# A change to a kernel

A Trainium2 kernel in raw Bass. Each change is traced through the code before it is run; then its result is given, and at the end why.

## The inputs

From the reference program:

~~~python
kernel_name = 'mk_xattn_ffn_d2_seqx_r4_a936d3'
~~~

The reference program's inputs, by name, type and shape:

~~~text
x: float32 [8, 256, 512]
ctx_2048: float32 [8, 256, 512]
mask_Bx1x2048_fk1: float32 [8, 1, 512]
mask_BxSx4224_bf0: bool [8, 256, 1056]
L0_xattn_Wq: float32 [256, 256]
L0_xattn_bq: float32 [256]
L0_xattn_Wk: float32 [256, 256]
L0_xattn_bk: float32 [256]
L0_xattn_Wv: float32 [256, 256]
L0_xattn_bv: float32 [256]
L0_ffn_weight1: bfloat16 [1408, 512]
L0_ffn_weight2: bfloat16 [1408, 512]
L0_ffn_weight3: bfloat16 [512, 1408]
L1_xattn_wq: float32 [512, 512]
L1_xattn_wk: float32 [512, 512]
L1_xattn_wv: float32 [512, 512]
L1_xattn_wo: float32 [512, 512]
L1_ffn_w1: float32 [1408, 512]
L1_ffn_w2: float32 [1408, 512]
L1_ffn_w3: float32 [512, 1408]
~~~

## The kernel

This version passes the check below. Parts that the changes do not touch are left out, as marked.

~~~python
from contextlib import ExitStack
import concourse.bass as bass
from concourse import mybir
F32 = mybir.dt.float32
BF16 = mybir.dt.bfloat16
FP16 = mybir.dt.float16
ALU = mybir.AluOpType
ACT = mybir.ActivationFunctionType
AX = mybir.AxisListType
P = 128
B = 8
S = 256
D = 512
F = 1408
DK = D // P
SK = S // P
FK = F // P
HEADS = 16
HD = S // HEADS
G = 4
NG = HEADS // G
LN_EPS = 1e-5
NEG = 1.0e6
Q_PART = [0, 0, 0, 1, 1, 2]
K_PART = [0, 1, 2, 0, 1, 0]
MASK_ROW = len(Q_PART) * HD
MASK_ROWS = 9
MAX_ROW = MASK_ROW + MASK_ROWS
STACK = MAX_ROW + 3
LEVEL = [-1.0, -0.6953125, -0.5234375, -0.39453125, -0.28515625, -0.1845703125, -0.09130859375, 0.0,
         0.07958984375, 0.1611328125, 0.24609375, 0.337890625, 0.44140625, 0.5625, 0.72265625, 1.0]
FROM = [None, -0.84375, -0.60546875, -0.45703125, -0.337890625, -0.234375, -0.1376953125, -0.04541015625,
        0.0400390625, 0.12060546875, 0.2041015625, 0.29296875, 0.390625, 0.50390625, 0.64453125, 0.86328125]
QB = 64
BLOCKS = F * D // QB
BPP = BLOCKS // P
SP_P = 88
ROUND = 1.5 * 2.0 ** 23
XS = 1024.0
HS = 64.0
def wait(eng, sem, value):
    if isinstance(value, int) and value <= 0:
        return
    eng.wait_ge(sem, value)
class Carrier:
    def __init__(self, engine, junk):
        self.engine, self.junk, self.n = engine, junk, 0
    def __call__(self):
        self.n = self.n % (self.junk.shape[1] - 1) + 1
        self.engine.tensor_tensor(self.junk[:, self.n:self.n + 1], self.junk[:, 0:1], self.junk[:, 0:1], ALU.add)
class Chain:
    def __init__(self, eng, sem, base=0):
        self.eng, self.sem, self.base, self.n = eng, sem, base, 0
    def __call__(self, instruction):
        instruction.then_inc(self.sem, 1)
        self.n += 1
        self.eng.wait_ge(self.sem, self.base + self.n)
def make_tools(nc, ctx):
    def sb(name, shape, dt):
        return ctx.enter_context(nc.sbuf_tensor(name, shape, dt))
    def ps(name, shape, dt=F32):
        return ctx.enter_context(nc.psum_tensor(name, shape, dt))
    def sem(name):
        return ctx.enter_context(nc.semaphore(name))
    return sb, ps, sem
def weights_block(nc, keep, dram, A):
    with ExitStack() as ctx:
# ... lines 68 to 94 left out
        rowk = sb("rows_k", [B, MASK_ROWS + 3, D], BF16)
        pt = [ps(f"turned{i}", [P, 1024], BF16) for i in range(2)]
        pm = ps("sums", [P, 512])
        w_in = [sem(f"w_in{w}") for w in range(3)]
# ... lines 99 to 127 left out
        def blocks_of(flat, w):
            return flat[w].rearrange("(i p j) -> p i j", p=P, j=width[w] // QB)
        jobs = []
        for w in range(3):
            for k in range(width[w] // P):
                for i in range(0, tiles[w], 8):
                    jobs.append((w, k, i, min(8, tiles[w] - i)))
        def on_dve(n):
            return jobs[n][0] == 2 and n % 2 == 1
        def first_of(w):
            return [j[0] for j in jobs].index(w)
        with nc.Block() as block:
            @block.sync
# ... lines 141 to 161 left out
            def _(pool):
                nc.gpsimd.memset(keep["identf"][:], 0.0).then_inc(const_a, 1)
                nc.gpsimd.memset(keep["identb"][:], 0.0).then_inc(const_a, 1)
                nc.gpsimd.memset(ones[:], 1.0).then_inc(const_b, 1)
                pool.wait_ge(const_a, 2)
                for t in (keep["identf"], keep["identb"]):
                    nc.gpsimd.affine_select(out=t[:], in_=t[:], compare_op=ALU.not_equal, fill=1.0, base=0,
                                            pattern=[[-1, P]], channel_multiplier=1).then_inc(const_b, 1)
            @block.scalar
            def _(act):
                def absolute(w):
                    act.wait_ge(tern, w) if w else None
                    act.dma_start(wf[:].rearrange("p (k f) -> p k f", k=flt[w].shape[1]), flt[w]).then_inc(wf_in, 16)
                    act.wait_ge(wf_in, 16 * (w + 1))
                    nc.scalar.activation(keep["f0"][2][:].rearrange("p f d -> p (f d)"), wf[:], ACT.Abs,
                                         accum_out=asum[:, w:w + 1]).then_inc(abs_done, 1)
                absolute(0)
                for w in range(3):
                    if w < 2:
                        absolute(w + 1)
                    for n, (v, k, i, m) in enumerate(jobs):
                        if v == w and not on_dve(n):
                            act.wait_ge(turned, n + 1)
                            nc.scalar.activation(keep["f0"][w][:, k, P * i:P * (i + m)], pt[n % 2][:, 0:P * m],
                                                 ACT.Copy).then_inc(turned_act, 1)
            @block.tensor
            def _(pe):
                pe.wait_ge(const_b, 3)
                def total(w):
                    pe.wait_ge(abs_done, w + 1)
                    if w:
                        pe.wait_ge(scaled, w)
                    nc.tensor.matmul(pm[:, w:w + 1], ones[:], asum[:, w:w + 1],
                                     start=True, stop=True).then_inc(gamma_pe, 1)
                total(0)
                pe.wait_ge(sum_done, 1)
                nc.tensor.matmul(pm[0:SP_P, 8:11], ones[0:SP_P, 0:SP_P], psum_[:],
                                 start=True, stop=True).then_inc(mean_pe, 1)
                for n, (w, k, i, m) in enumerate(jobs):
                    if w < 2 and first_of(w) == n:
                        total(w + 1)
# ... lines 203 to 207 left out
                    for e in range(m):
                        last = nc.tensor.transpose(pt[n % 2][:, P * e:P * (e + 1)],
                                                   src[:, i + e, P * k:P * (k + 1)], keep["identb"][:])
                    last.then_inc(turned, 1)
            @block.vector
            def _(dve):
# ... lines 214 to 217 left out
                def parts(src, a, b, c):
                    step(nc.vector.tensor_copy(a, src))
                    step(nc.vector.tensor_tensor(mr[:], src, a, ALU.subtract))
                    step(nc.vector.tensor_copy(b, mr[:]))
                    step(nc.vector.tensor_tensor(c, mr[:], b, ALU.subtract))
# ... lines 223 to 235 left out
                def ternary(w):
                    dve.wait_ge(gamma_pe, w + 1)
                    step(nc.vector.tensor_scalar(thr[:, w:w + 1], pm[:, w:w + 1], 0.5 / (F * D), 0.5e-8,
                                                 ALU.mult, ALU.add))
                    step(nc.vector.tensor_scalar(nthr[:, w:w + 1], thr[:, w:w + 1], -1.0, None, ALU.mult))
                    step(nc.vector.tensor_scalar(tm[:], wf[:], nthr[:, w:w + 1], None, ALU.is_lt))
                    nc.vector.scalar_tensor_tensor(keep["f1"][w][:].rearrange("p k f -> p (k f)"), wf[:],
                                                   thr[:, w:w + 1], tm[:], ALU.is_gt, ALU.subtract).then_inc(tern, 1)
                    dve.wait_ge(tern, w + 1)
# ... lines 245 to 265 left out
                for w in range(3):
# ... lines 267 to 286 left out
                    if w < 2:
                        ternary(w + 1)
                    for n, (v, k, i, m) in enumerate(jobs):
                        if v == w and on_dve(n):
                            dve.wait_ge(turned, n + 1)
                            nc.vector.tensor_copy(keep["f0"][w][:, k, P * i:P * (i + m)],
                                                  pt[n % 2][:, 0:P * m]).then_inc(turned_dve, 1)
                dve.wait_ge(turned_dve, sum(map(on_dve, range(len(jobs)))))
def head_attention_block(nc, keep, dram, A):
    with ExitStack() as ctx:
# ... lines 297 to 331 left out
        U = sb("U", [P, D], F32)
        rs = sb("rs", [P, DK, G], F32)
        O = sb("O", [P, DK, S], F32)
# ... lines 335 to 338 left out
        names = ("w_in const_ln x_in  cx_in cx_read xr_in xr_read out_done out_store ln_stat ln_var ln_rstd ln_done "
                 "mrow_in mrow_read msrc_in mtgt_in q_pe q_act q_mul q_pool q_store v_pe v_dve vt_ready a_pe max_done "
                 "nm_a nmp_done nm_pe nm_act b_pe exp_done av_pe av_act t_pe t_a t_done o_pe bias dch plch vt_zero vcopy")
        s = {n: sem(n) for n in names.split()}
        q_out = [sem(f"q_out{i}") for i in range(2)]
        filled = [sem(f"filled{i}") for i in range(NG)]
# ... lines 345 to 350 left out
        FILL = 16 * 8
        LNCH = 3
        MISC = {
# ... lines 354 to 359 left out
        PROLOGUE = [("q", 0, 0), ("k", 0, 0), ("q", 1, 0), ("k", 1, 0), ("v", 0, 0), ("v", 1, 0), ("nm", 0, 0)]
        def emptied(job, b):
            kind, i, ahead = job
            n = b + ahead
            if kind in "qk":
                return s["q_act"], 4 * n + 2 * i + (kind == "k") + 1
            if kind == "v":
                return s["v_dve"], 2 * n + i + 1
            if kind == "t":
                return s["t_done"], 4 * n + i + 1
            if kind == "nm":
                return s["nm_act"], 4 * n + i + 1
            return s["out_done"], 2 * n + i + 2
        def present(job, first, last):
            return not (job[2] < 0 and first) and not (job[2] > 0 and last)
        steady = [j for k in sorted(MISC) for j in MISC[k]]
        def before(job, b, first, last):
            here = [j for j in steady if present(j, first, last)]
            at = here.index(job)
            if at:
                return here[at - 1], b
            return (PROLOGUE[-1], b) if first else (steady[-1], b - 1)
        def a_unit(eng_wait, g_of, half, unit):
            return 8 * half + unit
        block = ctx.enter_context(nc.Block())
        def over_sequences(eng, body):
            body(0, True, False, False)
            with eng.Fori(1, B - 2) as b:
                body(b, False, False, False)
            body(B - 2, False, False, True)
            body(B - 1, False, True, True)
        @block.sync
        def _(sp):
# ... lines 393 to 398 left out
            def load_x(b):
                wait(sp, s["ln_done"], 2 * b)
                sp.dma_start(xin[:], x_t[b]).then_inc(s["x_in"], 16)
            def load_ctx(b):
                wait(sp, s["v_pe"], 2 * b)
                sp.dma_start(cx[:], c_t[b]).then_inc(s["cx_in"], 16)
            def load_msrc(b):
                wait(sp, s["vt_ready"], 4 * b)
                sp.dma_start(msrc[:], m_col[b], allow_slow_non_contiguous=True).then_inc(s["msrc_in"], 16)
            def load_mrow(b):
                wait(sp, s["mrow_read"], 4 * b)
                sp.dma_start(mrow[:], m_row[b, 0].partition_broadcast(P)).then_inc(s["mrow_in"], 16)
            def store_parts(b, ot):
                for n, to in enumerate((dram["q"], dram["k"])):
                    sp.wait_ge(s["q_pool"], 4 * b + 2 * ot + n + 1)
                    sp.dma_start(to[b, :, P * ot:P * (ot + 1), :].rearrange("r p t -> p r t"),
                                 qp[n][:]).then_inc(q_out[n], 16)
# ... lines 416 to 445 left out
            load_mrow(1)
            def body(b, first, last, ending):
                if not first:
                    wait(sp, s["out_done"], 2 * b - 1)
                    sp.dma_start(xres[:], x_t[b - 1]).then_inc(s["xr_in"], 16)
                if not ending:
                    load_x(b + 2)
                if not last:
                    store_parts(b + 1, 0)
                    fill(b + 1, 0)
                if not first:
                    sp.wait_ge(s["t_done"], 4 * b)
                sp.dma_start(mtgt[:], m_col[b], allow_slow_non_contiguous=True).then_inc(s["mtgt_in"], 16)
                if not first:
                    sp.wait_ge(s["out_done"], 2 * b + 1)
                    sp.dma_start(x1_t[b - 1], xout[:]).then_inc(s["out_store"], 16)
                if not last:
                    store_parts(b + 1, 1)
                    fill(b + 1, 1)
                if not last:
                    fill(b + 1, 2)
                if not last:
                    load_msrc(b + 1)
                if not ending:
                    load_mrow(b + 2)
                    load_ctx(b + 2)
                if not last:
                    fill(b + 1, 3)
# ... lines 474 to 479 left out
        def _(pe):
            def misc(job, b, first, last):
                kind, i, ahead = job
                n = b + ahead
                prev, at = before(job, b, first, last)
                wait(pe, *emptied(prev, at))
                run(kind, i, n)
# ... lines 487 to 518 left out
                    for tt in range(DK):
                        x = nc.tensor.transpose(pM[:, P * tt:P * (tt + 1)], O[:, tt, P * i:P * (i + 1)],
                                                keep["identf"][:])
                    x.then_inc(s["o_pe"], 1)
            def row_scores(b, g, u):
                if u == 0:
                    pe.wait_ge(filled[g], FILL * (b + 1))
                wait(pe, s["max_done"], 64 * b + 16 * g + u - 3)
                j, tt = u // 4, u % 4
                nc.tensor.matmul(pA[tt][:], Qs[0:MAX_ROW, g, j, P * tt:P * (tt + 1)], Ks[0:MAX_ROW, g, j, :],
                                 start=True, stop=True).then_inc(s["a_pe"], 1)
            def column_scores(b, g, c, j):
                if c == 0 and j == 0:
                    pe.wait_ge(maxrow[g], 16 * (b + 1))
                wait(pe, s["exp_done"], 64 * b + 16 * g + 4 * c + j - 1)
                nc.tensor.matmul(pB[j % 2][:], Ks[:, g, j, P * c:P * (c + 1)], Qs[:, g, j, :],
                                 start=True, stop=True).then_inc(s["b_pe"], 1)
            def values(b, g, c):
                pe.wait_ge(s["exp_done"], 64 * b + 16 * g + 4 * c + 4)
                if c == 0:
                    wait(pe, s["av_act"], 4 * b + g)
                    pe.wait_ge(s["vt_ready"], 4 * b + g + 1)
                for j in range(G):
                    x = nc.tensor.matmul(pV[32 * j:32 * (j + 1), :], vt[:, g % 2, c, j, :], prob[:, c, j, :],
                                         start=(c == 0), stop=(c == DK - 1))
                x.then_inc(s["av_pe"], 1)
            pe.wait_ge(s["w_in"], 96)
            prev = None
            for job in PROLOGUE[:-1]:
                if prev:
                    wait(pe, *emptied(prev, 0))
                run(job[0], job[1], 0)
                prev = job
            for u in range(16):
                row_scores(0, 0, u)
            wait(pe, *emptied(prev, 0))
            run("nm", 0, 0)
            for u in range(8):
                row_scores(0, 1, u)
            def body(b, first, last, ending):
                for g in range(NG):
                    for c in range(DK):
                        ahead = g + 1 if c < 2 else g + 2
                        nb, ng = (b, ahead) if ahead < NG else (b + 1, ahead - NG)
                        u0 = 8 + 4 * c if c < 2 else 4 * (c - 2)
                        for j in range(G):
                            column_scores(b, g, c, j)
                            if not (last and ahead >= NG):
                                row_scores(nb, ng, u0 + j)
                        jobs = [x for x in MISC.get((g, c), []) if present(x, first, last)]
                        if jobs:
                            misc(jobs[0], b, first, last)
                        if c:
                            values(b, g, c - 1)
                        elif g:
                            values(b, g - 1, DK - 1)
                        elif not first:
                            values(b - 1, NG - 1, DK - 1)
                        for x in jobs[1:]:
                            misc(x, b, first, last)
            over_sequences(pe, body)
            values(B - 1, NG - 1, DK - 1)
            wait(pe, *emptied(("t", 2, 0), B - 1))
            run("t", 3, B - 1)
            wait(pe, *emptied(("t", 3, 0), B - 1))
            run("o", 0, B - 1)
            wait(pe, *emptied(("o", 0, 0), B - 1))
            run("o", 1, B - 1)
        @block.scalar
        def _(act):
            def q_evac(b, i):
                for n, name in enumerate("qk"):
                    act.wait_ge(s["q_pe"], 4 * b + 2 * i + n + 1)
                    if n == 0:
                        act.wait_ge(s["bias"], 1)
                    wait(act, s["q_pool"], 4 * b + 2 * i + n - 1)
                    nc.scalar.activation(qf[n][:], pM[:], ACT.Identity, bias=(bq4 if n == 0 else bk)[:, i:i + 1],
                                         scale=0.25 if n == 0 else 1.0).then_inc(s["q_act"], 1)
            def nm_evac(b, g):
                act.wait_ge(s["nm_pe"], 4 * b + g + 1)
                if g >= 2:
                    act.wait_ge(maxrow[g - 2], 16 * (b + 1))
                else:
                    wait(act, maxrow[g + 2], 16 * b)
                nc.scalar.activation(nrow[g % 2][:], pM[0:3 * G, :], ACT.Copy).then_inc(s["nm_act"], 1)
                act.wait_ge(s["nm_act"], 4 * b + g + 1)
                act.dma_start(Qs[MAX_ROW:MAX_ROW + 3, g, :, :], nrow[g % 2][:]).then_inc(maxrow[g], 16)
            def exps(b, g, c):
                for j in range(G):
                    act.wait_ge(s["b_pe"], 64 * b + 16 * g + 4 * c + j + 1)
                    if j == 0:
                        wait(act, s["av_pe"], 16 * b + 4 * (g - 1) + c + 1)
                    nc.scalar.activation(prob[:, c, j, :], pB[j % 2][:], ACT.Exp).then_inc(s["exp_done"], 1)
            def av_evac(b, g):
                act.wait_ge(s["av_pe"], 16 * b + 4 * g + 4)
                wait(act, s["t_pe"], 4 * b + g)
                nc.scalar.activation(U[:], pV[:], ACT.Copy).then_inc(s["av_act"], 1)
            q_evac(0, 0)
            q_evac(0, 1)
            nm_evac(0, 0)
            def body(b, first, last, ending):
                for g in range(NG):
                    for c in range(DK):
                        exps(b, g, c)
                        if c == 0:
                            if g < 2 and not last:
                                q_evac(b + 1, g)
                            if g:
                                av_evac(b, g - 1)
                            elif not first:
                                av_evac(b - 1, NG - 1)
                        if c == 2:
                            if g < NG - 1:
                                nm_evac(b, g + 1)
                            elif not last:
                                nm_evac(b + 1, 0)
            over_sequences(act, body)
            av_evac(B - 1, NG - 1)
        @block.gpsimd
        def _(pool):
            carry = Carrier(nc.gpsimd, pjunk)
            nc.gpsimd.memset(halfpow[:], -0.5)
            nc.gpsimd.memset(pjunk[:], 0.0).then_inc(s["const_ln"], 1)
            nc.gpsimd.memset(vt[:], 0.0).then_inc(s["vt_zero"], 1)
            pool.wait_ge(s["vt_zero"], 1)
            nc.gpsimd.memset(vt[:, :, :, :, HD:HD + 1], 1.0).then_inc(s["vt_zero"], 1)
            pool.wait_ge(s["vt_zero"], 2)
            pool.wait_ge(s["const_ln"], 1)
            def ln_pow(b):
                pool.wait_ge(s["ln_var"], b + 1)
                wait(pool, s["ln_done"], 2 * b)
                nc.gpsimd.tensor_tensor(rstd[:], mv[:, :, 1], halfpow[:], ALU.pow).then_inc(s["ln_rstd"], 1)
            def split(b, i):
                for n in range(2):
                    e = 4 * b + 2 * i + n
                    base = 4 * e
                    pool.wait_ge(s["q_act"], e + 1)
                    if i == 0 and n == 0:
                        pool.wait_ge(s["mrow_in"], 16 * (b + 1))
                    wait(pool, q_out[n], 16 * (2 * b + i))
                    wait(pool, s["q_pool"], e)
                    nc.gpsimd.tensor_tensor(qf[n][:], qf[n][:], mrow[:], ALU.mult).then_inc(s["mrow_read"], 1)
                    pool.wait_ge(s["mrow_read"], e + 1)
                    carry()
                    nc.gpsimd.tensor_scalar(qp[n][:, 0, :], qf[n][:], 1.0, 0.0, ALU.mult, ALU.add).then_inc(s["plch"], 1)
                    pool.wait_ge(s["plch"], 3 * e + 1)
                    nc.gpsimd.tensor_tensor(qr[:], qf[n][:], qp[n][:, 0, :], ALU.subtract).then_inc(s["plch"], 1)
                    pool.wait_ge(s["plch"], 3 * e + 2)
                    carry()
                    nc.gpsimd.tensor_scalar(qp[n][:, 1, :], qr[:], 1.0, 0.0, ALU.mult, ALU.add).then_inc(s["plch"], 1)
                    pool.wait_ge(s["plch"], 3 * e + 3)
                    nc.gpsimd.tensor_tensor(qp[n][:, 2, :], qr[:], qp[n][:, 1, :], ALU.subtract).then_inc(s["q_pool"], 1)
            def max_parts(b, g):
                e = 4 * b + g
                src = nmx[:, g % 2, :, :]
                pool.wait_ge(s["max_done"], 16 * (e + 1))
                wait(pool, s["nm_pe"], e)
                wait(pool, s["nmp_done"], e)
                carry()
                nc.gpsimd.tensor_scalar(nmp[:, 0], src, 1.0, 0.0, ALU.mult, ALU.add).then_inc(s["nm_a"], 1)
                pool.wait_ge(s["nm_a"], 3 * e + 1)
                nc.gpsimd.tensor_tensor(nmr[:], src, nmp[:, 0], ALU.subtract).then_inc(s["nm_a"], 1)
                pool.wait_ge(s["nm_a"], 3 * e + 2)
                carry()
                nc.gpsimd.tensor_scalar(nmp[:, 1], nmr[:], 1.0, 0.0, ALU.mult, ALU.add).then_inc(s["nm_a"], 1)
                pool.wait_ge(s["nm_a"], 3 * e + 3)
                nc.gpsimd.tensor_tensor(nmp[:, 2], nmr[:], nmp[:, 1], ALU.subtract).then_inc(s["nmp_done"], 1)
            def value_group(b, g):
                if g == 0:
                    pool.wait_ge(s["v_dve"], 2 * b + 2)
                    pool.wait_ge(s["msrc_in"], 16 * (b + 1))
                wait(pool, s["av_pe"], 16 * b + 4 * (g - 1))
                carry()
                for c in range(DK):
                    x = nc.gpsimd.tensor_scalar(vt[:, g % 2, c, :, 0:HD],
                                                vst[:, c, 4 * HD * g:4 * HD * (g + 1)].rearrange("p (j d) -> p j d", d=HD),
                                                msrc[:, c:c + 1], 1.0, ALU.mult, ALU.mult)
                    x.then_inc(s["vt_ready"] if c == DK - 1 else s["vcopy"], 1)
            ln_pow(0)
            split(0, 0)
            split(0, 1)
            value_group(0, 0)
            ln_pow(1)
            max_parts(0, 0)
            def body(b, first, last, ending):
                for g in range(NG):
                    if g < NG - 1:
                        value_group(b, g + 1)
                        max_parts(b, g + 1)
                    elif not last:
                        value_group(b + 1, 0)
                        max_parts(b + 1, 0)
                    if not last and g < 2:
                        split(b + 1, g)
                    if g == 2 and not ending:
                        ln_pow(b + 2)
            over_sequences(pool, body)
        @block.vector
        def _(dve):
            def ln_stats(b):
                dve.wait_ge(s["x_in"], 16 * (b + 1))
                for k in range(SK):
                    nc.vector.bn_stats(st[:, k, :], xin[:, k, :]).then_inc(s["ln_stat"], 1)
                for k in range(SK):
                    dve.wait_ge(s["ln_stat"], 4 * b + k + 1)
                    carry()
                    nc.vector.bn_aggr(mv[:, k, :], st[:, k, :]).then_inc(s["ln_stat"], 1)
                dve.wait_ge(s["ln_stat"], 4 * b + 4)
                nc.vector.tensor_scalar(mv[:, :, 1], mv[:, :, 1], LN_EPS, None, ALU.add).then_inc(s["ln_var"], 1)
            def ln_apply(b):
                dve.wait_ge(s["ln_rstd"], b + 1)
                wait(dve, s["q_pe"], 4 * b - 1)
                for k in range(SK):
                    nc.vector.tensor_scalar(tgt[:, k, :], xin[:, k, :], mv[:, k, 0:1], rstd[:, k:k + 1],
                                            ALU.subtract, ALU.mult).then_inc(s["ln_done"], 1)
            def maxima(b, g, u0, n):
                for u in range(u0, u0 + n):
                    dve.wait_ge(s["a_pe"], 64 * b + 16 * g + u + 1)
                    if u == 0:
                        wait(dve, s["nmp_done"], 4 * b + g - 1)
                    nc.vector.tensor_reduce(nmx[:, g % 2, u // 4, u % 4:u % 4 + 1], pA[u % 4][:], AX.X, ALU.max,
                                            negate=True).then_inc(s["max_done"], 1)
            def v_evac(b, i):
                dve.wait_ge(s["v_pe"], 2 * b + i + 1)
                if i == 0:
                    wait(dve, s["vt_ready"], 4 * b)
                for k in range(2):
                    x = nc.vector.tensor_tensor(vst[:, 2 * i + k, :], pM[:, S * k:S * (k + 1)], bv[:], ALU.add)
                    x.then_inc(s["v_dve"] if k else s["dch"], 1)
            def normalise(b, g):
                e = 4 * b + g
                dve.wait_ge(s["t_pe"], e + 1)
                if g == 0:
                    dve.wait_ge(s["mtgt_in"], 16 * (b + 1))
                t4 = pM[:].rearrange("p (t j c) -> p t j c", t=DK, c=32)
                nc.vector.reciprocal(rs[:], t4[:, :, :, HD]).then_inc(s["t_a"], 1)
                dve.wait_ge(s["t_a"], 2 * e + 1)
                nc.vector.tensor_tensor(rs[:], rs[:], mtgt[:].unsqueeze(2).broadcast_to([P, DK, G]),
                                        ALU.mult).then_inc(s["t_a"], 1)
# ... lines 758 to 763 left out
            def residual(b):
                dve.wait_ge(s["xr_in"], 16 * (b + 1))
                dve.wait_ge(s["out_store"], 16 * b + 16)
                for i in range(SK):
                    dve.wait_ge(s["o_pe"], 2 * b + i + 1)
                    nc.vector.tensor_tensor(xout[:, i, :], pM[:], xres[:, i, :], ALU.add).then_inc(s["out_done"], 1)
# ... lines 770 to 783 left out
            maxima(0, 1, 0, 8)
            def body(b, first, last, ending):
                for g in range(NG):
                    for c in range(DK):
                        ahead = g + 1 if c < 2 else g + 2
                        nb, ng = (b, ahead) if ahead < NG else (b + 1, ahead - NG)
                        if not (last and ahead >= NG):
                            maxima(nb, ng, 8 + 4 * c if c < 2 else 4 * (c - 2), 4)
                        if c == 1:
                            if g:
                                normalise(b, g - 1)
                            elif not first:
                                normalise(b - 1, NG - 1)
                        if g == 0 and c == 3 and not first:
                            residual(b - 1)
                        if g == 2 and c == 1 and not ending:
                            ln_stats(b + 2)
                        if g == 2 and c == 2 and not ending:
                            ln_apply(b + 2)
                        if g == 2 and c == 3 and not last:
                            v_evac(b + 1, 0)
                            v_evac(b + 1, 1)
# ... lines 806 to 808 left out
def dense_block(nc, keep, dram, A, out):
    with ExitStack() as ctx:
        sb, ps, sem = make_tools(nc, ctx)
        wat = {n: sb("w1" + n, [P, DK, D], F32) for n in ("q", "k", "v", "o")}
        halfpow = sb("halfpow2", [P, 2], F32)
        vjunk = sb("vjunk2", [P, 64], F32)
        x = sb("x_res", [P, 2, SK, D], F32)
        xn = sb("x_norm", [P, SK, D], F32)
        st = sb("stats", [P, SK, 6], F32)
        mv = sb("meanvar", [P, SK, 2], F32)
        rstd = sb("rstd2", [P, SK], F32)
        xh = sb("xh", [P, DK, S], FP16)
        xl = sb("xl", [P, DK, S], FP16)
        xt = sb("xt", [P, DK, S], F32)
        th = sb("th", [P, 2, S], F32)
        ga = sb("gate", [P, 2, S], F32)
        hv = sb("hv", [P, 2, S], F32)
        hid0 = sb("hid0", [P, 3, FK, S], BF16)
        hid1 = sb("hid1", [P, 2, FK, S], FP16)
        qt = sb("qt", [P, DK, S], F32)
        kt = sb("kt", [P, DK, S], F32)
        v = [sb(f"v{h}", [P, SK, D], F32) for h in range(2)]
        cn = [sb(f"cn{h}", [P, SK, D], F32) for h in range(2)]
        ct = [sb(f"ct{h}", [P, DK, S], F32) for h in range(2)]
        pr = [sb(f"pr{h}", [P, SK, D], F32) for h in range(2)]
        pT = sb("pT", [P, DK, S], F32)
        oT = sb("oT", [P, DK, S], F32)
        mx = sb("mx", [P, SK], F32)
        bias = sb("bias", [P, SK], F32)
        rsum = [sb(f"rsum{h}", [P, SK], F32) for h in range(2)]
        rinv = sb("rinv", [P, SK], F32)
        bank = [ps(f"double{i}", [P, 2, D]) for i in range(4)]
        w_in = sem("w_in2")
        const = sem("const2")
        x_in = [sem(f"x_in{h}") for h in range(2)]
        c_in = [sem(f"c_in{h}") for h in range(2)]
        x_out = [sem(f"x_out{h}") for h in range(2)]
        made = sem("made")
        act_did = sem("act_did")
        dve_did = sem("dve_did")
        ln_var = sem("ln_var2")
        ln_rstd = sem("ln_rstd2")
        ln_done = sem("ln_done2")
        chain = sem("dve_chain")
        chain_a = sem("act_chain")
        UPS = [(f, min(2, FK - f)) for f in range(0, FK, 2)]
        def ups(l, h):
            return [("up", l, h, n) for n in range(len(UPS))]
        JOBS = (ups(0, 0) + [("turn", 0, 1, 0), ("down", 0, 0, 0)] + ups(0, 1)
                + [("turn", 1, 0, 0), ("down", 0, 1, 0), ("q", 1, 0, 0), ("k", 1, 0, 0), ("v", 1, 0, 0), ("s", 1, 0, 0),
                   ("turn", 1, 1, 0), ("q", 1, 1, 0), ("k", 1, 1, 0), ("v", 1, 1, 0), ("s", 1, 1, 0),
                   ("pt", 1, 0, 0), ("av", 1, 0, 0), ("wo", 1, 0, 0), ("pt", 1, 1, 0), ("av", 1, 1, 0),
                   ("turn", 2, 0, 0), ("wo", 1, 1, 0)]
                + ups(2, 0) + [("turn", 2, 1, 0), ("down", 2, 0, 0)] + ups(2, 1)
                + [("turn", 0, 0, 0), ("down", 2, 1, 0)])
        N = len(JOBS)
        assert N % 4 == 0
        ACTS = {"up", "q", "k", "v", "s", "pt", "av", "turn"}
        DVES = {"up", "s", "down", "wo"}
        def acts(job):
            return job[0] in ACTS
        def dves(job):
            return job[0] in DVES or (job[0] == "turn" and job[1] != 1)
        A_PER = sum(acts(j) for j in JOBS)
        D_PER = sum(dves(j) for j in JOBS)
        def at(n):
            return N + n if n < 0 else n
        def made_at(it, n):
            return N * it + n + 2
        def act_at(it, n):
            return A_PER * it + sum(acts(j) for j in JOBS[:n + 1]) + 1
        def dve_at(it, n):
            return D_PER * it + sum(dves(j) for j in JOBS[:n + 1]) + 1
        def find(kind, l, h, i=0):
            return JOBS.index((kind, l, h, i))
        def turn_count(fn, it, l, h):
            n = find("turn", l, h)
            if (l, h) == (0, 0):
                return {"made": N * (it - 1) + n + 2 if not isinstance(it, int) or it else 1,
                        "act": A_PER * (it - 1) + sum(acts(j) for j in JOBS[:n + 1]) + 1 if not isinstance(it, int) or it else 1,
                        "dve": D_PER * (it - 1) + sum(dves(j) for j in JOBS[:n + 1]) + 1 if not isinstance(it, int) or it else 1}[fn]
            return {"made": made_at, "act": act_at, "dve": dve_at}[fn](it, n)
        def ln_index(it, l, h):
            return 6 * it + 2 * l + h
        def over_pairs(eng, body):
            body(0)
            with eng.Fori(1, B // 2) as it:
                body(it)
        x_src = dram["x1"].rearrange("b (k p) d -> b p k d", p=P)
        o_dst = out.rearrange("b (k p) d -> b p k d", p=P)
        c_src = A["ctx"].rearrange("b (k p) d -> b p k d", p=P)
        ct_src = A["ctxt"].rearrange("b (k p) t -> b p k t", p=P)
        block = ctx.enter_context(nc.Block())
        @block.sync
        def _(sp):
            for h in range(2):
                sp.dma_start(x[:, h], x_src[h]).then_inc(x_in[h], 16)
            for n in ("q", "k", "v", "o"):
                sp.dma_start(wat[n][:], A[f"a1w{n}t"].rearrange("(k p) e -> p k e", p=P)).then_inc(w_in, 16)
            def contexts(it, h):
                sp.dma_start(cn[h][:], c_src[2 * it + h]).then_inc(c_in[h], 16)
                sp.dma_start(ct[h][:], ct_src[2 * it + h]).then_inc(c_in[h], 16)
            def body(it, last=False):
                for h in range(2):
                    wait(sp, made, made_at(it, find("av", 1, h)) - N)
                    contexts(it, h)
                for h in range(2):
                    sp.wait_ge(dve_did, dve_at(it, find("down", 2, h)) - (last and h == 1))
                    sp.dma_start(o_dst[2 * it + h], x[:, h]).then_inc(x_out[h], 16)
                    sp.wait_ge(x_out[h], 16 * (it + 1))
                    if not last:
                        sp.dma_start(x[:, h], x_src[2 * it + 2 + h]).then_inc(x_in[h], 16)
# ... lines 921 to 925 left out
        def _(pe):
            def turned_by(n):
                job = JOBS[n]
                if job[0] in ("up", "down", "wo") or (job[0] == "turn" and job[1] != 1):
                    return "dve"
                return "act"
            def free(it, n):
                m = n - 4
                if m >= 0:
                    sem_, val = (dve_did, dve_at(it, m)) if turned_by(m) == "dve" else (act_did, act_at(it, m))
                else:
                    m += N
                    sem_, val = (dve_did, dve_at(it, m) - D_PER) if turned_by(m) == "dve" else (act_did, act_at(it, m) - A_PER)
                if isinstance(val, int) and val <= 1:
                    return
                pe.wait_ge(sem_, val)
            def turn(it, l, h, ps_, ln_no):
                pe.wait_ge(ln_done, ln_no)
                for k in range(DK):
                    for t in range(SK):
                        c = (k % 2) * S + t * P
                        y = nc.tensor.transpose(ps_[:, k // 2, c:c + P], xn[:, t, P * k:P * (k + 1)], keep["identf"][:])
                return y
            def product(it, job, ps_):
                kind, l, h, i = job
                if kind == "up":
                    if i == 0:
                        pe.wait_ge(dve_did, turn_count("dve", it, l, h))
                    w = keep["f0"] if l == 0 else keep["f1"]
                    f0, m = UPS[i]
                    for e in range(m):
                        for n in range(2):
                            for k in range(DK):
                                for part in (xh, xl):
                                    y = nc.tensor.matmul(ps_[:, e, S * n:S * (n + 1)], w[n][:, k, P * (f0 + e):P * (f0 + e + 1)],
                                                         part[:, k, :], start=(k == 0 and part is xh),
                                                         stop=(k == DK - 1 and part is xl))
                    return y
                if kind == "down":
                    w = (keep["f0"] if l == 0 else keep["f1"])[2]
                    hid, parts = (hid0, 3) if l == 0 else (hid1, 2)
                    for f in range(FK):
                        if f % 2 == 0:
                            pe.wait_ge(dve_did, dve_at(it, find("up", l, h, f // 2)))
                        for r in range(parts):
                            for t in range(SK):
                                y = nc.tensor.matmul(ps_[:, t, :], hid[:, r, f, P * t:P * (t + 1)], w[:, f, :],
                                                     start=(f == 0 and r == 0), stop=(f == FK - 1 and r == parts - 1))
                    return y
                if kind in "qk":
                    if kind == "q":
                        pe.wait_ge(act_did, turn_count("act", it, 1, h))
                        if isinstance(it, int) and it == 0 and h == 0:
                            pe.wait_ge(w_in, 64)
                    for e in range(DK):
                        for k in range(DK):
                            y = nc.tensor.matmul(ps_[:, e // 2, (e % 2) * S:(e % 2 + 1) * S],
                                                 wat[kind][:, k, P * e:P * (e + 1)], xt[:, k, :],
                                                 start=(k == 0), stop=(k == DK - 1))
                    return y
                if kind == "v":
                    for t in range(SK):
                        for k in range(DK):
                            y = nc.tensor.matmul(ps_[:, t, :], xt[:, k, P * t:P * (t + 1)], wat["v"][:, k, :],
                                                 start=(k == 0), stop=(k == DK - 1))
                    return y
                if kind == "s":
                    pe.wait_ge(act_did, act_at(it, find("k", 1, h)))
                    pe.wait_ge(c_in[h], 32 * (it + 1))
                    for t in range(SK):
                        for n, keys in enumerate((ct[h], kt)):
                            for k in range(DK):
                                y = nc.tensor.matmul(ps_[:, t, S * n:S * (n + 1)], qt[:, k, P * t:P * (t + 1)], keys[:, k, :],
                                                     start=(k == 0), stop=(k == DK - 1))
                    return y
                if kind == "pt":
                    pe.wait_ge(act_did, act_at(it, find("s", 1, h)))
                    for k in range(DK):
                        for t in range(SK):
                            c = (k % 2) * S + t * P
                            y = nc.tensor.transpose(ps_[:, k // 2, c:c + P], pr[h][:, t, P * k:P * (k + 1)],
                                                    keep["identf"][:])
                    return y
                if kind == "av":
                    pe.wait_ge(act_did, act_at(it, find("pt", 1, h)))
                    for e in range(DK):
                        for k in range(DK):
                            val = cn[h] if k < SK else v[h]
                            y = nc.tensor.matmul(ps_[:, e // 2, (e % 2) * S:(e % 2 + 1) * S],
                                                 val[:, k % SK, P * e:P * (e + 1)], pT[:, k, :],
                                                 start=(k == 0), stop=(k == DK - 1))
                    return y
                pe.wait_ge(act_did, act_at(it, find("av", 1, h)))
                for t in range(SK):
                    for k in range(DK):
                        y = nc.tensor.matmul(ps_[:, t, :], oT[:, k, P * t:P * (t + 1)], wat["o"][:, k, :],
                                             start=(k == 0), stop=(k == DK - 1))
                return y
            turn(0, 0, 0, bank[(N - 2) % 4], 2).then_inc(made, 1)
            def body(it, last=False):
                for n, job in enumerate(JOBS):
                    if last and job == ("turn", 0, 0, 0):
                        continue
                    free(it, n)
                    if job[0] == "turn":
                        idx = ln_index(it, job[1], job[2]) + (6 if job[1:3] == (0, 0) else 0)
                        y = turn(it, job[1], job[2], bank[n % 4], 2 * idx + 2)
                    else:
                        y = product(it, job, bank[n % 4])
                    y.then_inc(made, 1)
            body(0)
            with pe.Fori(1, B // 2 - 1) as it:
                body(it)
            body(B // 2 - 1, True)
        @block.scalar
        def _(act):
            def part(it, n, job, count):
# ... lines 1043 to 1045 left out
                flat = src[:].rearrange("p a b -> p (a b)")
                if kind == "turn":
                    if l == 1:
                        wait(act, made, made_at(it, find("v", 1, 1)) - N if h == 0 else made_at(it, find("v", 1, 0)))
                        y = nc.scalar.activation(xt[:].rearrange("p k t -> p (k t)"), flat, ACT.Copy)
                    else:
                        y = nc.scalar.activation(xh[:].rearrange("p k t -> p (k t)"), flat, ACT.Copy, scale=XS)
                elif kind == "up":
                    m = UPS[i][1]
                    wait(act, dve_did, dve_at(it, n) - 1)
                    y = nc.scalar.activation(th[:, 0:m, :], src[:, 0:m, 0:S], ACT.Tanh, scale=0.5 / XS)
                elif kind in ("q", "k", "v", "pt", "av"):
                    dst = {"q": qt, "k": kt, "v": v[h], "pt": pT, "av": oT}[kind]
                    y = nc.scalar.activation(dst[:].rearrange("p a b -> p (a b)"), flat, ACT.Copy)
                else:
                    act.wait_ge(dve_did, dve_at(it, n))
                    for t in range(SK):
                        y = nc.scalar.activation(pr[h][:, t, :], src[:, t, :], ACT.Exp, bias=bias[:, t:t + 1],
                                                 scale=float(D) ** -0.5, accum_out=rsum[h][:, t:t + 1])
                        if t < SK - 1:
                            y.then_inc(chain_a, 1)
                y.then_inc(act_did, 1)
            part(0, N - 2, JOBS[N - 2], 1)
            def body(it, last=False):
                for n, job in enumerate(JOBS):
                    if acts(job) and not (last and job == ("turn", 0, 0, 0)):
                        part(it, n, job, made_at(it, n))
            body(0)
# ... lines 1074 to 1077 left out
        def _(pool):
            nc.gpsimd.memset(halfpow[:], -0.5).then_inc(const, 1)
            pool.wait_ge(const, 1)
            def power(n):
                pool.wait_ge(ln_var, n + 1)
                wait(pool, ln_done, 2 * n)
                nc.gpsimd.tensor_tensor(rstd[:], mv[:, :, 1], halfpow[:], ALU.pow).then_inc(ln_rstd, 1)
            power(0)
            with pool.Fori(1, 3 * B) as n:
                power(n)
        @block.vector
        def _(dve):
# ... lines 1090 to 1111 left out
            def part(it, n, job, count, acount, step):
                kind, l, h, i = job
                src = bank[n % 4]
                flat = src[:].rearrange("p a b -> p (a b)")
                if kind == "turn":
                    dve.wait_ge(act_did, acount)
                    nc.vector.scalar_tensor_tensor(xl[:].rearrange("p k t -> p (k t)"), flat, XS,
                                                   xh[:].rearrange("p k t -> p (k t)"), ALU.mult,
                                                   ALU.subtract).then_inc(dve_did, 1)
                elif kind == "up":
                    f0, m = UPS[i]
                    dve.wait_ge(act_did, acount)
                    a, b_ = src[:, 0:m, 0:S], src[:, 0:m, S:2 * S]
                    if i == 0:
                        o = find("down", l, 1 - h)
                        wait(dve, made, made_at(it, o) if h else made_at(it, o) - N)
                    if l == 0:
# ... lines 1129 to 1135 left out
                    else:
                        step(nc.vector.scalar_tensor_tensor(ga[:, 0:m], th[:, 0:m], 1.0, b_, ALU.add, ALU.mult))
                        step(nc.vector.tensor_scalar(hid1[:, 0, f0:f0 + m, :], ga[:, 0:m], 0.5 * HS / XS, None, ALU.mult))
                        nc.vector.scalar_tensor_tensor(hid1[:, 1, f0:f0 + m, :], ga[:, 0:m], 0.5 * HS / XS,
                                                       hid1[:, 0, f0:f0 + m, :], ALU.mult,
                                                       ALU.subtract).then_inc(dve_did, 1)
                elif kind == "down":
                    dve.wait_ge(made, count)
                    s_ = 0.5 / (XS * XS) if l == 0 else 1.0 / HS
# ... lines 1145 to 1166 left out
            def body(it, last=False, base=None):
                step = Chain(dve, chain, base)
                for n, job in enumerate(JOBS):
                    if not dves(job) or (last and job == ("turn", 0, 0, 0)):
                        continue
                    skipped = last and n == N - 1
                    part(it, n, job, made_at(it, n) - skipped, act_at(it, n), step)
                    kind, l, h, _ = job
                    if kind in ("down", "wo") and l < 2:
                        dve.wait_ge(dve_did, dve_at(it, n))
                        norm(it, l + 1, h, step)
                    elif kind == "down" and not last:
                        norm(it + 1, 0, h, step)
                return step.n
# ... lines 1181 to 1184 left out
def build(nc, A, out, stop_after=3):
    dram = {
        "peak": nc.dram_tensor("scr_peak", (3, BLOCKS), F32, kind="Internal").ap(),
        "rep": nc.dram_tensor("scr_rep", (3, BLOCKS), BF16, kind="Internal").ap(),
        "rowq": nc.dram_tensor("scr_rowq", (B, MASK_ROWS, D), BF16, kind="Internal").ap(),
        "rowk": nc.dram_tensor("scr_rowk", (B, MASK_ROWS + 3, D), BF16, kind="Internal").ap(),
        "q": nc.dram_tensor("scr_q", (B, 3, S, D), BF16, kind="Internal").ap(),
        "k": nc.dram_tensor("scr_k", (B, 3, S, D), BF16, kind="Internal").ap(),
        "x1": nc.dram_tensor("scr_x1", (B, S, D), F32, kind="Internal").ap(),
# ... lines 1194 to 1206 left out
_INS = {
# ... lines 1208 to 1211 left out
_TURNED = {
# ... lines 1213 to 1216 left out
_HEAD_INNER = ("a0bq", "a0bk", "a0wqt", "a0wkt")
def laid_out(name, a):
    import numpy as np
    if name in _TURNED:
        a = np.swapaxes(a, -1, -2)
    if name in _HEAD_INNER:
        a = a.reshape(a.shape[:-1] + (NG, G, HD)).swapaxes(-1, -2).reshape(a.shape)
    return np.ascontiguousarray(a)
def kernel(**inputs):
# ... lines 1226 to 1230 left out
    for name, of in list(_INS.items()) + list(_TURNED.items()):
        a = laid_out(name, np.asarray(inputs[of]))
        arrays[f"in_{name}"] = a
        A[name] = nc.dram_tensor(f"in_{name}", a.shape, mybir.dt.from_np(a.dtype), kind="ExternalInput").ap()
    out = nc.dram_tensor("out_x", (B, S, D), F32, kind="ExternalOutput").ap()
# ... lines 1236 to 1239 left out
~~~

## The check

Each version is built for the chip and then run in the instruction-level simulator with its race detector on. The run must end, and the outputs must be finite and agree with the reference within bounds. A version can fail by a data race, a semaphore race, a deadlock, NaN or inf, wrong values, a read of memory that it has not written, or a refusal by the build. The simulator fills memory that was never written with NaN and refuses most reads of bytes that still belong to an earlier tile.

## Change 1, to the kernel above

~~~diff
--- before.py
+++ after.py
@@ -561,11 +561,13 @@
                         ahead = g + 1 if c < 2 else g + 2
                         nb, ng = (b, ahead) if ahead < NG else (b + 1, ahead - NG)
                         u0 = 8 + 4 * c if c < 2 else 4 * (c - 2)
+                        jobs = [x for x in MISC.get((g, c), []) if present(x, first, last)]
                         for j in range(G):
                             column_scores(b, g, c, j)
                             if not (last and ahead >= NG):
                                 row_scores(nb, ng, u0 + j)
-                        jobs = [x for x in MISC.get((g, c), []) if present(x, first, last)]
+                            if j == 1 and jobs and jobs[0][0] == "t":
+                                misc(jobs.pop(0), b, first, last)
                         if jobs:
                             misc(jobs[0], b, first, last)
                         if c:
@@ -648,8 +650,8 @@
                 pool.wait_ge(s["ln_var"], b + 1)
                 wait(pool, s["ln_done"], 2 * b)
                 nc.gpsimd.tensor_tensor(rstd[:], mv[:, :, 1], halfpow[:], ALU.pow).then_inc(s["ln_rstd"], 1)
-            def split(b, i):
-                for n in range(2):
+            def split(b, i, which=(0, 1)):
+                for n in which:
                     e = 4 * b + 2 * i + n
                     base = 4 * e
                     pool.wait_ge(s["q_act"], e + 1)
@@ -702,14 +704,16 @@
             max_parts(0, 0)
             def body(b, first, last, ending):
                 for g in range(NG):
+                    if not last and g < 2:
+                        split(b + 1, g, (0,))
                     if g < NG - 1:
+                        max_parts(b, g + 1)
                         value_group(b, g + 1)
-                        max_parts(b, g + 1)
                     elif not last:
+                        max_parts(b + 1, 0)
                         value_group(b + 1, 0)
-                        max_parts(b + 1, 0)
                     if not last and g < 2:
-                        split(b + 1, g)
+                        split(b + 1, g, (1,))
                     if g == 2 and not ending:
                         ln_pow(b + 2)
             over_sequences(pool, body)
@@ -855,9 +859,9 @@
         def ups(l, h):
             return [("up", l, h, n) for n in range(len(UPS))]
         JOBS = (ups(0, 0) + [("turn", 0, 1, 0), ("down", 0, 0, 0)] + ups(0, 1)
-                + [("turn", 1, 0, 0), ("down", 0, 1, 0), ("q", 1, 0, 0), ("k", 1, 0, 0), ("v", 1, 0, 0), ("s", 1, 0, 0),
-                   ("turn", 1, 1, 0), ("q", 1, 1, 0), ("k", 1, 1, 0), ("v", 1, 1, 0), ("s", 1, 1, 0),
-                   ("pt", 1, 0, 0), ("av", 1, 0, 0), ("wo", 1, 0, 0), ("pt", 1, 1, 0), ("av", 1, 1, 0),
+                + [("turn", 1, 0, 0), ("down", 0, 1, 0), ("k", 1, 0, 0), ("q", 1, 0, 0), ("v", 1, 0, 0), ("turn", 1, 1, 0),
+                   ("s", 1, 0, 0), ("k", 1, 1, 0), ("q", 1, 1, 0), ("pt", 1, 0, 0), ("v", 1, 1, 0), ("s", 1, 1, 0),
+                   ("av", 1, 0, 0), ("pt", 1, 1, 0), ("wo", 1, 0, 0), ("av", 1, 1, 0),
                    ("turn", 2, 0, 0), ("wo", 1, 1, 0)]
                 + ups(2, 0) + [("turn", 2, 1, 0), ("down", 2, 0, 0)] + ups(2, 1)
                 + [("turn", 0, 0, 0), ("down", 2, 1, 0)])
@@ -973,7 +977,7 @@
                                                      start=(f == 0 and r == 0), stop=(f == FK - 1 and r == parts - 1))
                     return y
                 if kind in "qk":
-                    if kind == "q":
+                    if kind == "k":
                         pe.wait_ge(act_did, turn_count("act", it, 1, h))
                         if isinstance(it, int) and it == 0 and h == 0:
                             pe.wait_ge(w_in, 64)
~~~

### Trace

1. The diff, hunk by hunk.
 - Head PE `body`: `jobs` is formed before the `j` loop, and a leading "t" job is issued after `j == 1` (pM, U, `av_act`, `t_pe`).
 - `split` gains `which`, so one call can handle only one of q or k (qf, qp, qr; `mrow_read`, `plch`, `q_pool`).
 - Head Pool `body`: half 0 of `split` goes first, then `max_parts`, then `value_group`, then half 1.
 - `JOBS` in the dense block: k now precedes q, and turn, s, pt, v, av and wo are interleaved differently (banks `n % 4`, qt, kt, xt, pT, oT, pr, `made`, `act_did`, `dve_did`).
 - `product`: the wait for the turned xt, and `w_in`, move from "q" to "k".

2. Head PE. Can the earlier t hang? MISC and `run` are partly left out, so the cell of t is not printed. If it sits at (g,1), as DVE's `normalise` at `c == 1` suggests, t needs U from `av_evac(b, g-1)`. ACT issues that at (g,0) after `exps(b,g,0)` and before `exps(b,g,1)`. It needs `values(b,g-1,3)`, which PE issued at (g,0). The PE order of jobs is unchanged, so `before` still names the right previous user of pM. The emptiers ACT and DVE that are printed at c == 0 (`q_evac`), c == 2 (`nm_evac`) and (2,3) (`v_evac`) come before it. No cycle shows on the printed lines.

3. `split` halves. The counts use `e = 4*b + 2*i + n`. For b+1 = 1 the sequence is still e = 4, 5 (g = 0), then 6, 7 (g = 1), so `mrow_read`, `plch` up to 3e+3 and `q_pool` stay monotone. The half for n = 0 waits `q_act >= e+1`; of Pool's counts, ACT's q evacuation for n = 0 waits only `q_pool` at e-1, which comes from earlier halves. `store_parts` on sync waits `q_pool` in the same order n = 0, 1. `qr` is shared, but `wait(pool, s["q_pool"], e)` at the head of each half orders it. This closes.

4. Pool's swapped `max_parts` and `value_group`. Does `max_parts(b, g+1)` wait on something that needs `value_group(b, g+1)`? It waits `max_done >= 16*(4b+g+2)`, whose row scores PE issues in (g,0) and (g,1). PE's `values` there need at most `vt_ready >= 4b+g+1`, which is `value_group(b,g)` from the previous Pool trip. For g = 0, b = 0 that is `value_group(0,0)` in the prologue. At g = 3, `max_parts(b+1,0)` needs scores at (3,0) and (3,1), and `values(b,3,0)` needs group 3, done in trip 2. DVE's `v_evac(b+1,0)` at (2,3) waits `vt_ready >= 4(b+1)`, supplied by trip 2, whose `max_parts(b,3)` needs maxima up to (2,1) only. `value_group` keeps its own `av_pe` wait for the vt slot. No cycle.

5. JOBS counts. The reordered stretch had 16 entries and still has 16: turn, down, k, q, v, turn, s, k, q, pt, v, s, av, pt, wo, av. N is unchanged, so `N % 4 == 0` holds. Call the index of ("k",1,0) i. Then q = i+1, v = i+2, turn(1,1) = i+3, s = i+4, k(1,1) = i+5, q = i+6, pt(1,0) = i+7, v = i+8, s(1,1) = i+9, av(1,0) = i+10, pt(1,1) = i+11, wo(1,0) = i+12, av(1,1) = i+13.

6. xt. The evacuation of turn(1,1) overwrites xt; ACT waits `made_at(it, find("v", 1, 0))` there, and v(1,0) at i+2 is still the last of k, q, v. For h = 0 it waits v(1,1) of the previous pair, also the last reader. The first reader is now k, and the moved test `kind == "k"` puts the turn wait and `w_in >= 64` there; q and v follow on PE after it. This closes.

7. qt and kt. s reads both:
 `nc.tensor.matmul(ps_[:, t, S * n:S * (n + 1)], qt[:, k, P * t:P * (t + 1)], keys[:, k, :]`
 Its only ACT wait of its own is
 `pe.wait_ge(act_did, act_at(it, find("k", 1, h)))`.
 In the old order q came before k, and ACT increments in job order, so k's count covered q's. Now does anything cover q? Let act_did be X after k(1,0)'s evacuation; q(1,0)'s raises it to X+1. s waits for X.
 The other waits PE passes before s(1,0):
 - `free` for s: m = i+4-4 = i, k, the same X.
 - `free` for turn(1,1): m = i-1, down(0,1), a DVE count.
 - turn's `ln_done`: its norm follows down(0,1), not q.
 - `free` for v: m = i-2, turn(1,0), `act_did` at an earlier count.
 - `c_in`: DMA.
 None reaches X+1.

8. Does some indirect chain force q's evacuation? The ACT write `nc.scalar.activation(dst..., flat, ACT.Copy)` with dst = qt happens on q's `made` and announces itself only through `act_did` X+1. PE issues v (8 matmuls) and turn after q, then s, without asking for that count. The Trainium skill's overview states that the engines run in parallel and synchronise only through semaphores, so nothing holds s back until qt is written.

9. For h = 1: k(1,1) = i+5, q = i+6, then pt(1,0), v, s. s(1,1) waits k's count; its `free` is m = i+5, again k. pt(1,0) waits `act_at` of s(1,0), at i+4, earlier than q(1,1). `free` for v is m = i+4. So the same gap exists for the second sequence, in every trip of the pair loop.

10. What would be seen? On timing, v's matmuls and the turn lie between q and s, so the evacuation of q would likely finish before s reads; the numbers may well be right. On a late ACT the first read would meet unwritten bytes or the previous sequence's q. The unordered pair itself, ACT writing qt and TensorE reading it, is there on every schedule.

11. Remaining places. kt: k(1,1)'s evacuation follows its `made`, which follows s(1,0) on PE. pT: pt(1,1) at i+11 follows av(1,0) at i+10, so overwriting pT after its `made` is ordered. oT: av(1,1) at i+13 follows wo(1,0) at i+12. `bias`, rewritten for s(1,1): PE's pt(1,0) at i+7 waited for the exps of s(1,0), and s(1,1) comes later. `av`, `pt` and `wo` each name their own evacuation count. Bank reuse through `free` is computed from the new JOBS. The DVE order down, s, s, wo, wo is the same. `norm` is left out, but its order of calls is unchanged.

12. Weighing. The Pool and head PE changes show no fault on the printed lines. The swap of k and q leaves the s job waiting for the earlier of its two evacuations, so the read of qt is unordered against ACT's write, for both h. This is certain by the semaphores whatever the timing, and the race detector should report it. Forecast: a data race on qt in the dense block; unwritten data or wrong values are the less likely faces of the same fault.

Verdict before the run: it fails with a data race (chance of passing: 4 in 100).

### Result

The version failed with a data race.

~~~text
RaceCondition: Single-core race (core 0)
READ(qt) without proper synchronization with prior op WRITE(qt) which is Activation instruction #685, but this READ is only synchronized with Activation instructions through #684.
Prior Instruction I-9656 : ACT Activation wait:S[made]>=19 out=[dt.float32@qt_set:[[1024, 128], [1, 1024]]] in=[dt.float32@double1_set:[[1024, 128], [1, 1024]], 0, 1, 0] func=ActivationFunctionType.Copy  update:S[act_did]++1
Current Instruction I-6325 :  PE Matmult wait:S[c_in0]>=32 out=[dt.float32@double0_set:[[1024, 128], [1, 256]]] in=[dt.float32@ct0_set:[[1024, 128], [1, 256]], dt.float32@qt_set:[[1024, 128], [1, 128]]] start_tensor_calc=True stop_tensor_calc=False tile_size=(128, 128) tile_position=(0, 0) 
~~~

## Trying a fix

Step 7 found this fault. Prior I-9656 waits `made` >= 19, which is q(1,0) at job 17 in `double1`; current I-6325 is the first matmul of s(1,0), reading `ct0` and `qt`. Its wait covers ACT #684; #685 needs q's count.

~~~diff
--- before.py
+++ after.py
@@ -995,5 +995,5 @@
                     return y
                 if kind == "s":
-                    pe.wait_ge(act_did, act_at(it, find("k", 1, h)))
+                    pe.wait_ge(act_did, act_at(it, find("q", 1, h)))
                     pe.wait_ge(c_in[h], 32 * (it + 1))
                     for t in range(SK):
~~~

Waiting for q's count orders the qt write before s, and it still covers kt, because k's evacuation precedes q's on ACT. For job 17 the threshold becomes 17 instead of 16. Neither sequence gains a cycle: q's product precedes s on PE, and ACT's earlier exps need only an earlier s. The same line serves both h. The remaining risk is a later fault in the reordered dense jobs, likely in lines left out around DVE's s and wo. Chance of passing: 90 in 100.

The patched version passed the check.

The run confirms that waiting for q's count orders the `qt` read for both sequences, and that no later fault shows in the check; it was not run on a chip. The patch cures the fault with a single added requirement, the evacuation that s reads. No part of the change is given up. The early t job, the Pool order and the new `JOBS` passed together, so none of them was tested alone.

## Why change 1 failed

A wait on a running count covers only the increments up to the one it names. The Trainium skill's overview adds that engines run in parallel and are ordered only by semaphores. Before the change q came first, so k's later count on the in-order ACT queue covered `qt` as well. A chip is exposed too: a late ACT copy would let TensorE read an old or unwritten `qt`.

The trace in hindsight. Step 7 decided it: s waits for X while q's copy ends at X+1, and no other wait on the way reaches X+1. Step 9 finds the same gap for h = 1; the message shows the h = 0 case.

One clause of step 4 is loose: PE issues only units 8 to 15 of group g+1 in (g,0) and (g,1), while units 0 to 7 are issued earlier, so its finding of no cycle stands. Step 11's clause on `av`, `pt` and `wo` is loose too: pt waits for s's count, av for pt's and wo for av's. av also reads `v[h]`, which pt's count covers because v(1,h) still precedes pt(1,h) on ACT. Step 5's 16 entries and its indices recount correctly, as do the `free` targets i and i+5.

Step 2 rested partly on the left-out `MISC` and `run`, and step 11 on the left-out `norm`. The patched version keeps the early t job, the reordered Pool body and the new `JOBS`, and it passed, so what steps 2 and 11 left open is settled for the check, not for a chip.

To carry over. When two producers on one engine are swapped and a consumer waits on a single running count, check that the count it names still reaches that of the last producer it reads, or that another wait on its way does.
